# Layer-norm epilogue redistributed over engines: side sums transposed and stored with the residual, factors computed on GpSimd, rows normalised on ScalarE

A Trainium2 kernel in raw Bass, reviewed for correctness before it was run.

## The reference

~~~python
import numpy as np
import jax
import jax.numpy as jnp
def _softmax(x, axis=-1):
    return jax.nn.softmax(x, axis=axis)
def _gelu(x):
    return jax.nn.gelu(x, approximate=True)
def _silu(x):
    return jax.nn.silu(x)
def _sigmoid(x):
    return jax.nn.sigmoid(x)
def _layernorm(x, axis=-1, eps=1e-5):
    m = jnp.mean(x, axis=axis, keepdims=True)
    v = jnp.var(x, axis=axis, keepdims=True)
    return (x - m) / jnp.sqrt(v + eps)
def _scatter_add(tgt, idx, src, axis=0):
    return tgt.at[idx].add(src)
def _segment_sum(src, seg, n):
    return jax.ops.segment_sum(src, seg, n)
kernel_name = 'mk_adj_resnorm_d2_adj_128_ea44a4'
def setup_inputs(seed: int = 0):
    np.random.seed(seed)
    _w = jnp.asarray
    def _rec_inputs():
        import jax
        import jax.numpy as jnp
        _gk = jax.random.key(seed)
        x = -0.000929 + 1 * jax.random.normal(jax.random.fold_in(_gk, 1), (8192, 128), jnp.float32)
        _w = (1.0 + jnp.arange(8192, dtype=jnp.float32)) ** -0.5
        _w = _w / _w.mean()
        _pij = jnp.clip(0.000976562 * _w[:, None] * _w[None, :], 0.0, 1.0)
        _a = jax.random.uniform(jax.random.fold_in(_gk, 2), (8192, 8192)) < _pij
        _a = jnp.logical_or(_a, jnp.swapaxes(_a, -1, -2))
        _a = jnp.logical_or(_a, jnp.eye(8192, dtype=bool))
        _af = _a.astype(jnp.float32)
        _af = _af * jax.random.uniform(jax.random.fold_in(_gk, 3), (8192, 8192), jnp.float32, 0.05, 5.41998)
        adj = _af
        return x, adj
    x, adj = _rec_inputs()
    def _L0_gnn_setup():
        import jax, jax.numpy as jnp
        import numpy as np
        IN_F, OUT_F = (128, 128)
        R, LEV, N = (2, 2, 8192)
        JD = (R - 1) * LEV + 1
        key = jax.random.key(seed)
        ks = jax.random.split(key, 7)
        x = jax.random.normal(ks[0], (N, IN_F), dtype=jnp.float32)
        d_list = jax.random.uniform(ks[1], (JD, N), dtype=jnp.float32)
        U = jax.random.normal(ks[2], (N, N), dtype=jnp.float32)
        Vt = jax.random.normal(ks[3], (N, N), dtype=jnp.float32)
        bound = float(np.sqrt(6.0 / (IN_F + OUT_F)))
        weight = jax.random.uniform(ks[4], (IN_F, OUT_F), dtype=jnp.float32, minval=-bound, maxval=bound)
        filt = jax.random.uniform(ks[5], (JD, N), dtype=jnp.float32, minval=0.9, maxval=1.1)
        bias = jnp.zeros((OUT_F,), dtype=jnp.float32)
        return {'x': x, 'd_list': d_list, 'U': U, 'Vt': Vt, 'weight': weight, 'filt': filt, 'bias': bias}
    _L0_gnn_all = _L0_gnn_setup()
    _L0_gnn_in = {k: v for k, v in _L0_gnn_all.items() if k in ('d_list', 'weight', 'filt', 'bias', )}
    del _L0_gnn_all
    def _L1_gnn_setup():
        import jax, jax.numpy as jnp
        import numpy as np
        N, E, D = (8192, 8192, 128)
        key = jax.random.key(seed)
        k1, k2 = jax.random.split(key)
        X = jax.random.normal(k1, (N, D), dtype=jnp.float32)
        H = jax.random.uniform(k2, (N, E), dtype=jnp.float32)
        return {'X': X, 'H': H}
    _L1_gnn_all = _L1_gnn_setup()
    _L1_gnn_in = {k: v for k, v in _L1_gnn_all.items() if k in ()}
    del _L1_gnn_all
    return {
        "x": x,
        "adj": adj,
        "L0_gnn_d_list": _L0_gnn_in["d_list"],
        "L0_gnn_weight": _L0_gnn_in["weight"],
        "L0_gnn_filt": _L0_gnn_in["filt"],
        "L0_gnn_bias": _L0_gnn_in["bias"],
    }
def reference(x, adj, L0_gnn_d_list, L0_gnn_weight, L0_gnn_filt, L0_gnn_bias):
    import jax
    import jax.numpy as jnp
    def _L0_gnn_ref(x, d_list, U, Vt, weight, filt, bias):
        import jax, jax.numpy as jnp
        import numpy as np
        IN_F, OUT_F = (128, 128)
        R, LEV, N = (2, 2, 8192)
        JD = (R - 1) * LEV + 1
        xw = x @ weight
        Vxw = Vt @ xw
        scale = jnp.sum(d_list * filt * d_list, axis=0)
        out = U @ (scale[:, None] * Vxw)
        return out + bias
    def _L1_gnn_ref(X, H):
        import jax, jax.numpy as jnp
        import numpy as np
        N, E, D = (8192, 8192, 128)
        msg = jnp.matmul(H.T, X)
        inv_deg = 1.0 / H.sum(axis=0)
        inv_deg = jnp.where(jnp.isinf(inv_deg), 0.0, inv_deg)
        return msg * inv_deg[:, None]
    x = _layernorm(x + _L0_gnn_ref(x, L0_gnn_d_list, adj, adj, L0_gnn_weight, L0_gnn_filt, L0_gnn_bias), axis=-1)
    x = _layernorm(x + _L1_gnn_ref(x, adj), axis=-1)
    return x
_drawn_inputs = setup_inputs
def setup_inputs(seed=0):
    import zlib
    import numpy as np
    out = dict(_drawn_inputs(seed))
    spreads = {'L0_gnn_bias': (0.0, 0.1)}
    factors = {}
    for name, (base, spread) in spreads.items():
        noise = np.random.default_rng([zlib.crc32(name.encode()), seed]).standard_normal(out[name].shape)
        drawn = base * np.exp(spread * noise) if base else spread * noise
        out[name] = jnp.asarray(drawn.astype(out[name].dtype))
    for name, factor in factors.items():
        out[name] = (out[name] * factor).astype(out[name].dtype)
    return out
~~~

## The kernel before

This version passed the check below.

~~~python
from contextlib import ExitStack
import concourse.bass as bass
from concourse import mybir
F32 = mybir.dt.float32
F32R = mybir.dt.float32r
BF16 = mybir.dt.bfloat16
U32 = mybir.dt.uint32
ALU = mybir.AluOpType
ACT = mybir.ActivationFunctionType
AX = mybir.AxisListType
P = 128
CHUNK = 1024
BANK = 512
HALVES = CHUNK // BANK
TILES = CHUNK // P
PAIR = 2
UNITS = TILES // PAIR
UNIT = PAIR * CHUNK
LO_RING = 2
EPS = 1e-5
LARGEST_WITHOUT_INVERSE = 2.0 ** -128
def build(nc, x, xT, A, AT, d, filt, weight, bias, out):
    N = x.shape[0]
    NC = N // CHUNK
    T = N // P
    NR = d.shape[1]
    assert NC % 2 == 0 and NC >= 4
    A_units = A.rearrange("(j u two p) i -> j u p two i", u=UNITS, two=PAIR, p=P)
    AT_units = AT.rearrange("(j u two p) i -> j u p two i", u=UNITS, two=PAIR, p=P)
    x_chunks = x.rearrange("(c t p) f -> c p t f", t=TILES, p=P)
    out_chunks = out.rearrange("(c t p) f -> c p t f", t=TILES, p=P)
    def first_block(phase, I):
        if phase == 1:
            return NC * I
        if phase == 2:
            return NC * NC + NC * I - I * (I - 1) // 2
        return NC * NC + NC * (NC + 1) // 2 + NC * I
    with ExitStack() as ctx:
        def sb(name, shape, dt=F32):
            return ctx.enter_context(nc.sbuf_tensor(name, shape, dt))
        def sem(name):
            return ctx.enter_context(nc.semaphore(name))
        features = sb("features", [P, 2, N])
        partial = sb("partial", [P, N])
        raw = sb("raw", [P, UNITS, UNIT])
        hi = sb("hi", [P, UNITS, UNIT], F32R)
        lo = sb("lo", [P, LO_RING, UNIT], F32R)
        HB = TILES // 2 * P
        w_hi = sb("w_hi", [P, 2, 2, HB], F32R)
        w_lo = sb("w_lo", [P, 2, 2, HB], F32R)
        turn = sb("turn", [P, CHUNK])
        rows = sb("rows", [P, TILES, P])
        deg_parts = sb("deg_parts", [P, NC, T])
        inv_deg = sb("inv_deg", [P, T])
        no_inv = sb("no_inv", [P, T], U32)
        zero_col = sb("zero_col", [P, T])
        ones = sb("ones", [P, T])
        abs_deg = sb("abs_deg", [P, T])
        d_sb = sb("d_sb", [P, NR, T])
        filt_sb = sb("filt_sb", [P, NR, T])
        scale = sb("scale", [P, T])
        w_sb = sb("w_sb", [P, P])
        bias_sb = sb("bias_sb", [P, 1])
        ident = sb("ident", [P, P])
        zeros = sb("zeros", [P, BANK], BF16)
        stats = sb("stats", [P, TILES, 6])
        mean = sb("mean", [P, TILES])
        spread = sb("spread", [P, TILES])
        var = sb("var", [P, TILES])
        eps_sb = sb("eps_sb", [P, 1])
        std = sb("std", [P, TILES])
        rstd = sb("rstd", [P, TILES])
        newton = sb("newton", [P, TILES])
        main = [ctx.enter_context(nc.psum_tensor(f"main{p}", [P, HALVES, BANK], F32)) for p in range(2)]
        side = [ctx.enter_context(nc.psum_tensor(f"side{p}", [P, HALVES, BANK], F32)) for p in range(2)]
        xt_loaded = [sem(f"xt_loaded{c}") for c in range(NC)]
        small_loaded = sem("small_loaded")
        w_loaded = sem("w_loaded")
        consts_ready = sem("consts_ready")
        xw_summed = sem("xw_summed")
        xw_ready = sem("xw_ready")
        side_zeroed = sem("side_zeroed")
        scale_step = sem("scale_step")
        raw_loaded = [sem(f"raw_loaded{u}") for u in range(UNITS)]
        hi_ready = sem("hi_ready")
        lo_ready = sem("lo_ready")
        unit_done = sem("unit_done")
        w_hi_ready = sem("w_hi_ready")
        w_lo_ready = sem("w_lo_ready")
        turn_ready = sem("turn_ready")
        turned = sem("turned")
        released = sem("released")
        rows_moved = sem("rows_moved")
        norm_step = sem("norm_step")
        var_ready = sem("var_ready")
        std_ready = sem("std_ready")
        normed = sem("normed")
        deg_step = sem("deg_step")
        block = ctx.enter_context(nc.Block())
        def walk(eng, work, epilogue):
            def chunk1(I, par):
                first, _ = epilogue(1, I - 1, I - 1, 1 - par)
                work(1, I, I, NC * I, par, False, first)
                if not (isinstance(I, int) and I == NC - 1):
                    with eng.Fori(I + 1, NC) as J:
                        work(1, I, J, (NC - 1) * I + J, par, False, {})
                with eng.Fori(0, I) as J:
                    work(1, I, J, (NC - 1) * I + NC + J, par, True, {})
            work(1, 0, 0, 0, 0, False, {})
            with eng.Fori(1, NC) as J:
                work(1, 0, J, J, 0, False, {})
            with eng.Fori(0, NC // 2 - 1) as q:
                chunk1(2 * q + 1, 1)
                chunk1(2 * q + 2, 0)
            chunk1(NC - 1, 1)
            for I in range(NC):
                B = first_block(2, I)
                kind, chunk = (2, I - 1) if I else (1, NC - 1)
                first, second = epilogue(kind, chunk, NC + I - 1, (I + 1) % 2)
                work(2, I, I, B, I % 2, False, first)
                if I + 1 < NC:
                    work(2, I, I + 1, B + 1, I % 2, False, second)
                else:
                    for hook in second.values():
                        hook()
                if I + 2 < NC:
                    with eng.Fori(I + 2, NC) as J:
                        work(2, I, J, B - I + J, I % 2, False, {})
            def chunk3(I, par, kind):
                B = first_block(3, I)
                first, second = epilogue(kind, I - 1 if kind == 3 else NC - 1, 2 * NC + I - 1, 1 - par)
                work(3, I, 0, B, par, False, first)
                work(3, I, 1, B + 1, par, False, second)
                with eng.Fori(2, NC) as J:
                    work(3, I, J, B + J, par, False, {})
            chunk3(0, 0, 2)
            with eng.Fori(0, NC // 2 - 1) as q:
                chunk3(2 * q + 1, 1, 3)
                chunk3(2 * q + 2, 0, 3)
            chunk3(NC - 1, 1, 3)
            first, second = epilogue(3, NC - 1, 3 * NC - 1, 1)
            for hook in (*first.values(), *second.values()):
                hook()
        def is_first(B):
            return isinstance(B, int) and B == 0
        def operands(phase, dual):
            return slice(0, 2) if dual else slice(1, 2) if phase == 2 else slice(0, 1)
        @block.sync
        def _(sp):
            sp.dma_start(w_sb[:, :], weight).then_inc(w_loaded, 16)
            for c in range(NC):
                sp.dma_start(partial[:, c * CHUNK:(c + 1) * CHUNK],
                             xT[:, c * CHUNK:(c + 1) * CHUNK]).then_inc(xt_loaded[c], 16)
            def load(phase, I, J, B, par, dual, hooks):
                units = A_units if phase == 3 else AT_units
                for u in range(UNITS):
                    if not is_first(B):
                        sp.wait_ge(lo_ready, UNITS * B - UNITS + u + 1)
                    sp.dma_start(raw[:, u, :].rearrange("p (two i) -> p two i", two=PAIR),
                                 units[J, u, :, :, bass.ds(I * CHUNK, CHUNK)]).then_inc(raw_loaded[u], 16)
            walk(sp, load, lambda kind, chunk, m, par: ({}, {}))
        @block.gpsimd
        def _(pool):
            pool.memset(ident[:, :], 0.0).then_inc(consts_ready, 1)
            pool.wait_ge(consts_ready, 1)
            pool.affine_select(out=ident[:, :], in_=ident[:, :], compare_op=ALU.not_equal, fill=1.0,
                               base=0, pattern=[[-1, P]], channel_multiplier=1).then_inc(consts_ready, 1)
            pool.memset(zeros[:, :], 0.0).then_inc(consts_ready, 1)
            pool.memset(eps_sb[:, :], EPS).then_inc(consts_ready, 1)
            pool.memset(zero_col[:, :], 0.0).then_inc(consts_ready, 1)
            pool.memset(ones[:, :], 1.0).then_inc(consts_ready, 1)
            pool.dma_start(d_sb[:, :, :], d).then_inc(small_loaded, 16)
            pool.dma_start(filt_sb[:, :, :], filt).then_inc(small_loaded, 16)
            pool.dma_start(bias_sb[:, :], bias).then_inc(small_loaded, 16)
            pool.dma_start(rows[:, :, :], x_chunks[0]).then_inc(rows_moved, 16)
            with pool.Fori(1, NC) as c:
                pool.wait_ge(normed, c)
                pool.dma_start(rows[:, :, :], x_chunks[c]).then_inc(rows_moved, 16)
            with pool.Fori(0, NC) as c:
                pool.wait_ge(normed, c + NC + 1)
                pool.dma_start(out_chunks[c], rows[:, :, :]).then_inc(rows_moved, 16)
            pool.wait_ge(rows_moved, 32 * NC)
        @block.scalar
        def _(act):
            def split_features(phase, J, B, dual, half):
                ops = operands(phase, dual)
                if not is_first(B):
                    act.wait_ge(unit_done, UNITS * B - UNITS + 2 * half + 2)
                if dual:
                    act.wait_ge(released, J + 2)
                elif phase == 1:
                    act.wait_ge(xw_ready, NC)
                elif phase == 2:
                    act.wait_ge(released, J + 2)
                else:
                    act.wait_ge(normed, J + 1)
                act.activation(w_hi[:, half, ops, :],
                               features[:, ops, bass.ds(J * CHUNK + half * HB, HB)], ACT.Copy).then_inc(w_hi_ready, 1)
            def split(phase, I, J, B, par, dual, hooks):
                for u in range(UNITS):
                    act.wait_ge(raw_loaded[u], 16 * B + 16)
                    if not is_first(B):
                        act.wait_ge(unit_done, UNITS * B - UNITS + u + 1)
                    if phase == 1:
                        for k in range(PAIR):
                            part = slice(k * CHUNK, (k + 1) * CHUNK)
                            at = bass.ds(J * TILES + PAIR * u + k, 1)
                            done = act.activation(hi[:, u, part], raw[:, u, part], ACT.Copy,
                                                  accum_out=deg_parts[:, I, at])
                        done.then_inc(hi_ready, 1)
                    else:
                        act.activation(hi[:, u, :], raw[:, u, :], ACT.Copy).then_inc(hi_ready, 1)
                    if u % 2 == 0:
                        split_features(phase, J, B, dual, u // 2)
                    if u in hooks:
                        hooks[u]()
            def epilogue(kind, chunk, m, par):
                def copy_out():
                    if kind == 1:
                        act.wait_ge(unit_done, UNITS * NC * (m + 1))
                    else:
                        act.wait_ge(unit_done, UNITS * first_block(3, m - 2 * NC + 1))
                    act.wait_ge(turned, m + 1)
                    if kind == 1:
                        act.activation(partial[:, bass.ds(chunk * CHUNK, CHUNK)],
                                       side[par][:, :, :].rearrange("p h n -> p (h n)"), ACT.Copy)
                    act.activation(turn[:, :], main[par][:, :, :].rearrange("p h n -> p (h n)"),
                                   ACT.Copy).then_inc(turn_ready, 1)
                def deviation():
                    act.wait_ge(var_ready, m - NC + 1)
                    act.activation(std[:, :], var[:, :], ACT.Sqrt, bias=eps_sb[:, :]).then_inc(std_ready, 1)
                if kind == 1:
                    return {3: copy_out}, {}
                if kind == 2:
                    return {}, {2: deviation}
                return {3: copy_out}, {2: deviation}
            act.wait_ge(consts_ready, 6)
            for c in range(NC):
                act.wait_ge(xw_summed, c + 1)
                banks = (main[1], side[1])[c % 2]
                act.activation(features[:, 0, c * CHUNK:(c + 1) * CHUNK],
                               banks[:, :, :].rearrange("p h n -> p (h n)"), ACT.Copy).then_inc(xw_ready, 1)
            act.wait_ge(xw_ready, NC)
            act.sem_inc(released, 1)
            act.wait_ge(side_zeroed, 1)
            walk(act, split, epilogue)
        @block.vector
        def _(dve):
            def split_features(phase, J, B, dual, half):
                ops = operands(phase, dual)
                dve.wait_ge(w_hi_ready, 2 * B + half + 1)
                dve.tensor_tensor(w_lo[:, half, ops, :],
                                  features[:, ops, bass.ds(J * CHUNK + half * HB, HB)],
                                  w_hi[:, half, ops, :].bitcast(F32), ALU.subtract).then_inc(w_lo_ready, 1)
            def split(phase, I, J, B, par, dual, hooks):
                for u in range(UNITS):
                    if u % 2 == 0:
                        split_features(phase, J, B, dual, u // 2)
                    dve.wait_ge(hi_ready, UNITS * B + u + 1)
                    if not (is_first(B) and u < LO_RING):
                        dve.wait_ge(unit_done, UNITS * B + u + 1 - LO_RING)
                    dve.tensor_tensor(lo[:, u % LO_RING, :], raw[:, u, :], hi[:, u, :].bitcast(F32),
                                      ALU.subtract).then_inc(lo_ready, 1)
                    if u in hooks:
                        hooks[u]()
            def invert_degrees():
                deg = inv_deg[:, :]
                dve.tensor_reduce(deg, deg_parts[:, :, :].rearrange("p c t -> p t c"), AX.X,
                                  ALU.add).then_inc(deg_step, 1)
                dve.wait_ge(deg_step, 1)
                dve.scalar_tensor_tensor(out=abs_deg[:, :], in0=deg, scalar=-1.0, in1=deg, op0=ALU.mult,
                                         op1=ALU.max).then_inc(deg_step, 1)
                dve.wait_ge(deg_step, 2)
                dve.tensor_scalar(no_inv[:, :], abs_deg[:, :], LARGEST_WITHOUT_INVERSE, None,
                                  ALU.is_le).then_inc(deg_step, 1)
                dve.wait_ge(deg_step, 3)
                dve.copy_predicated(deg, no_inv[:, :], ones[:, :]).then_inc(deg_step, 1)
                dve.wait_ge(deg_step, 4)
                dve.reciprocal(inv_deg[:, :], deg).then_inc(deg_step, 1)
                dve.wait_ge(deg_step, 5)
                dve.copy_predicated(inv_deg[:, :], no_inv[:, :], zero_col[:, :]).then_inc(deg_step, 1)
                dve.wait_ge(deg_step, 6)
            norm_steps = 9
            def epilogue(kind, chunk, m, par):
                turned_rows = main[par][:, :, :].rearrange("p h (t f) -> p (h t) f", f=P)
                tiles = bass.ds(chunk * TILES, TILES)
                columns = bass.ds(chunk * CHUNK, CHUNK)
                def per_row(column):
                    return column[:, tiles].unsqueeze(2).to_broadcast([P, TILES, P])
                def scale_rows():
                    dve.wait_ge(turned, m + 2)
                    dve.tensor_tensor(features[:, 1, columns].rearrange("p (t f) -> p t f", f=P),
                                      turned_rows, per_row(scale), ALU.mult).then_inc(released, 1)
                def add_parts():
                    dve.wait_ge(unit_done, UNITS * first_block(2, chunk + 1))
                    dve.wait_ge(turned, m + 1)
                    dve.scalar_tensor_tensor(out=turn[:, :], in0=main[par][:, :, :].rearrange("p h n -> p (h n)"),
                                             scalar=bias_sb[:, 0:1], in1=partial[:, columns],
                                             op0=ALU.add, op1=ALU.add).then_inc(turn_ready, 1)
                def moments_of_rows():
                    step = norm_steps * (m - NC)
                    dve.wait_ge(turned, m + 2)
                    if kind == 2:
                        dve.wait_ge(rows_moved, 16 * (chunk + 1))
                        dve.tensor_tensor(rows[:, :, :], turned_rows, rows[:, :, :], ALU.add)\
                           .then_inc(released, 1)
                    else:
                        dve.wait_ge(rows_moved, 16 * (NC + chunk))
                        dve.tensor_tensor(rows[:, :, :], turned_rows, per_row(inv_deg), ALU.mult)\
                           .then_inc(released, 1)
                    dve.wait_ge(released, m + 2)
                    if kind == 3:
                        dve.tensor_tensor(rows[:, :, :], rows[:, :, :],
                                          features[:, 0, columns].rearrange("p (t f) -> p t f", f=P),
                                          ALU.add).then_inc(norm_step, 1)
                    else:
                        dve.sem_inc(norm_step, 1)
                    dve.wait_ge(norm_step, step + 1)
                    for t in range(TILES):
                        done = dve.bn_stats(stats[:, t, :], rows[:, t, :])
                    done.then_inc(norm_step, 1)
                    dve.wait_ge(norm_step, step + 2)
                    even, odd = stats[:, :, 0:3], stats[:, :, 3:6]
                    dve.tensor_tensor(mean[:, :], even[:, :, 1], odd[:, :, 1], ALU.add)
                    dve.tensor_tensor(spread[:, :], even[:, :, 1], odd[:, :, 1], ALU.subtract)
                    dve.tensor_tensor(var[:, :], even[:, :, 2], odd[:, :, 2], ALU.add).then_inc(norm_step, 1)
                    dve.wait_ge(norm_step, step + 3)
                    dve.tensor_scalar(mean[:, :], mean[:, :], 0.5, None, ALU.mult)
                    dve.scalar_tensor_tensor(out=spread[:, :], in0=spread[:, :], scalar=0.25, in1=spread[:, :],
                                             op0=ALU.mult, op1=ALU.mult).then_inc(norm_step, 1)
                    dve.wait_ge(norm_step, step + 4)
                    dve.scalar_tensor_tensor(out=var[:, :], in0=var[:, :], scalar=1.0 / P, in1=spread[:, :],
                                             op0=ALU.mult, op1=ALU.add).then_inc(var_ready, 1)
                def norm_rows():
                    step = norm_steps * (m - NC)
                    dve.wait_ge(std_ready, m - NC + 1)
                    dve.wait_ge(var_ready, m - NC + 1)
                    dve.reciprocal(rstd[:, :], std[:, :]).then_inc(norm_step, 1)
                    dve.wait_ge(norm_step, step + 5)
                    dve.tensor_tensor(newton[:, :], rstd[:, :], rstd[:, :], ALU.mult).then_inc(norm_step, 1)
                    dve.wait_ge(norm_step, step + 6)
                    dve.scalar_tensor_tensor(out=newton[:, :], in0=var[:, :], scalar=EPS, in1=newton[:, :],
                                             op0=ALU.add, op1=ALU.mult).then_inc(norm_step, 1)
                    dve.wait_ge(norm_step, step + 7)
                    dve.tensor_scalar(newton[:, :], newton[:, :], -0.5, 1.5, ALU.mult, ALU.add).then_inc(norm_step, 1)
                    dve.wait_ge(norm_step, step + 8)
                    dve.tensor_tensor(rstd[:, :], rstd[:, :], newton[:, :], ALU.mult).then_inc(norm_step, 1)
                    dve.wait_ge(norm_step, step + 9)
                    for t in range(TILES):
                        if kind == 2:
                            to = features[:, 0, bass.ds(chunk * CHUNK + t * P, P)]
                        else:
                            to = rows[:, t, :]
                        done = dve.tensor_scalar(to, rows[:, t, :], mean[:, t:t + 1], rstd[:, t:t + 1],
                                                 ALU.subtract, ALU.mult)
                    done.then_inc(normed, 1)
                    if kind == 2 and isinstance(chunk, int) and chunk == NC - 1:
                        invert_degrees()
                if kind == 1:
                    return {3: scale_rows}, {}
                if kind == 2:
                    return {1: add_parts, 3: moments_of_rows}, {3: norm_rows}
                return {3: moments_of_rows}, {3: norm_rows}
            dve.memset(side[0][:, :, :], 0.0).then_inc(side_zeroed, 1)
            dve.wait_ge(small_loaded, 48)
            dve.tensor_tensor(filt_sb[:, :, :], d_sb[:, :, :], filt_sb[:, :, :], ALU.mult).then_inc(scale_step, 1)
            dve.wait_ge(scale_step, 1)
            dve.tensor_tensor(filt_sb[:, :, :], filt_sb[:, :, :], d_sb[:, :, :], ALU.mult).then_inc(scale_step, 1)
            dve.wait_ge(scale_step, 2)
            dve.tensor_tensor(scale[:, :], filt_sb[:, 0, :], filt_sb[:, 1, :], ALU.add).then_inc(scale_step, 1)
            for r in range(2, NR):
                dve.wait_ge(scale_step, r + 1)
                dve.tensor_tensor(scale[:, :], scale[:, :], filt_sb[:, r, :], ALU.add).then_inc(scale_step, 1)
            dve.wait_ge(scale_step, NR + 1)
            dve.wait_ge(consts_ready, 6)
            walk(dve, split, epilogue)
        @block.tensor
        def _(pe):
            def multiply(phase, I, J, B, par, dual, hooks):
                into = (main[par], side[par])
                for u in range(UNITS):
                    half, base = u // 2, (u % 2) * PAIR * P
                    weights = [[w[:, half, op, base + k * P:base + (k + 1) * P] for k in range(PAIR)]
                               for w in (w_hi, w_lo) for op in range(2)]
                    start = u == 0 and hooks is not None and "start" in hooks
                    def add(tile, w, first):
                        for n, op in enumerate((0, 1) if dual else (1,) if phase == 2 else (0,)):
                            for k in range(PAIR):
                                for b in range(HALVES):
                                    done = pe.matmul(into[n][:, b, :], weights[2 * w + op][k],
                                                     tile[:, k * CHUNK + b * BANK:k * CHUNK + (b + 1) * BANK],
                                                     start=first and k == 0, stop=False, skip_group_check=True)
                        return done
                    if u % 2 == 0:
                        pe.wait_ge(w_lo_ready, 2 * B + half + 1)
                    pe.wait_ge(hi_ready, UNITS * B + u + 1)
                    add(hi[:, u, :], 0, start)
                    add(hi[:, u, :], 1, False)
                    pe.wait_ge(lo_ready, UNITS * B + u + 1)
                    add(lo[:, u % LO_RING, :], 0, False).then_inc(unit_done, 1)
                    if hooks and u in hooks:
                        hooks[u]()
            def work(phase, I, J, B, par, dual, hooks):
                first = (phase == 3 and isinstance(J, int) and J == 0) or (phase < 3 and J is I)
                if first:
                    n = NC * (phase - 1) + I
                    if not is_first(n):
                        pe.wait_ge(released, n)
                    if phase == 1 and not (isinstance(I, int) and I == 0):
                        for b in range(HALVES):
                            pe.matmul(side[par][:, b, :], zeros[:, 0:P], zeros[:, :], start=True, stop=False,
                                      skip_group_check=True)
                    hooks = {**hooks, "start": True}
                multiply(phase, I, J, B, par, dual, hooks)
            def epilogue(kind, chunk, m, par):
                def transpose():
                    pe.wait_ge(turn_ready, m + 1)
                    for h in range(HALVES):
                        for t in range(BANK // P):
                            done = pe.transpose(main[par][:, h, t * P:(t + 1) * P],
                                                turn[:, h * BANK + t * P:h * BANK + (t + 1) * P], ident[:, :])
                    done.then_inc(turned, 1)
                return {2: transpose}, {}
            pe.wait_ge(w_loaded, 16)
            pe.wait_ge(consts_ready, 6)
            for c in range(NC):
                pe.wait_ge(xt_loaded[c], 16)
                if c >= 2:
                    pe.wait_ge(xw_ready, c - 1)
                banks = (main[1], side[1])[c % 2]
                for t in range(TILES):
                    done = pe.matmul(banks[:, t * P // BANK, t * P % BANK:t * P % BANK + P],
                                     partial[:, c * CHUNK + t * P:c * CHUNK + (t + 1) * P], w_sb[:, :],
                                     start=True, stop=True, skip_group_check=True)
                done.then_inc(xw_summed, 1)
            pe.sem_inc(turned, 1)
            walk(pe, work, epilogue)
def kernel(x, adj, L0_gnn_d_list, L0_gnn_weight, L0_gnn_filt, L0_gnn_bias):
    import numpy as np
    import concourse.bacc as bacc
    from concourse.bass_utils import run_bass_kernel_spmd
    def by_row_tile(a):
        a = np.asarray(a)
        return np.ascontiguousarray(a.reshape(a.shape[0], -1, P).transpose(2, 0, 1))
    x, adj, bias = np.asarray(x), np.asarray(adj), np.asarray(L0_gnn_bias)
    arrays = {
        "x": np.ascontiguousarray(x),
        "xT": np.ascontiguousarray(x.T),
        "A": np.ascontiguousarray(adj),
        "AT": np.ascontiguousarray(adj.T),
        "d": by_row_tile(L0_gnn_d_list),
        "filt": by_row_tile(L0_gnn_filt),
        "weight": np.ascontiguousarray(np.asarray(L0_gnn_weight)),
        "bias": np.ascontiguousarray(bias.reshape(P, 1)),
    }
    nc = bacc.Bacc("TRN2", target_bir_lowering=False, num_devices=1)
    args = [nc.dram_tensor(name, a.shape, F32, kind="ExternalInput").ap() for name, a in arrays.items()]
    out = nc.dram_tensor("out", x.shape, F32, kind="ExternalOutput").ap()
    build(nc, *args, out)
    r = run_bass_kernel_spmd(nc, [arrays], core_ids=[0])
    return r.results[0]["out"]
~~~

## The change

The change takes epilogue work off VectorE. The partial sums in the `side` banks are now transposed at the end of each phase 1 chunk and stored in `partial` by rows, with the `x` residual already added. After that, a phase 2 epilogue is one biased copy, one transpose and one add. GpSimd turns the `bn_stats` output into `rstd` and `shift` using a power and one Newton step, and ScalarE applies `rstd * row + shift` with its scale and bias operands.

~~~diff
--- before.py
+++ after.py
@@ -63,21 +63,22 @@
         bias_sb = sb("bias_sb", [P, 1])
         ident = sb("ident", [P, P])
         zeros = sb("zeros", [P, BANK], BF16)
         stats = sb("stats", [P, TILES, 6])
-        mean = sb("mean", [P, TILES])
+        mean2 = sb("mean2", [P, TILES])
         spread = sb("spread", [P, TILES])
         var = sb("var", [P, TILES])
-        eps_sb = sb("eps_sb", [P, 1])
-        std = sb("std", [P, TILES])
         rstd = sb("rstd", [P, TILES])
         newton = sb("newton", [P, TILES])
+        factors = sb("factors", [P, 5, TILES])
+        shift = sb("shift", [P, TILES])
         main = [ctx.enter_context(nc.psum_tensor(f"main{p}", [P, HALVES, BANK], F32)) for p in range(2)]
         side = [ctx.enter_context(nc.psum_tensor(f"side{p}", [P, HALVES, BANK], F32)) for p in range(2)]
         xt_loaded = [sem(f"xt_loaded{c}") for c in range(NC)]
         small_loaded = sem("small_loaded")
         w_loaded = sem("w_loaded")
         consts_ready = sem("consts_ready")
+        CONSTS = 10
         xw_summed = sem("xw_summed")
         xw_ready = sem("xw_ready")
         side_zeroed = sem("side_zeroed")
         scale_step = sem("scale_step")
@@ -90,11 +91,15 @@
         turn_ready = sem("turn_ready")
         turned = sem("turned")
         released = sem("released")
         rows_moved = sem("rows_moved")
-        norm_step = sem("norm_step")
-        var_ready = sem("var_ready")
-        std_ready = sem("std_ready")
+        residual_added = sem("residual_added")
+        stats_ready = sem("stats_ready")
+        factor_step = sem("factor_step")
+        norm_ready = sem("norm_ready")
+        scaled = sem("scaled")
+        side_turn_ready = sem("side_turn_ready")
+        side_turned = sem("side_turned")
         normed = sem("normed")
         deg_step = sem("deg_step")
         block = ctx.enter_context(nc.Block())
         def walk(eng, work, epilogue):
@@ -165,19 +170,56 @@
             pool.wait_ge(consts_ready, 1)
             pool.affine_select(out=ident[:, :], in_=ident[:, :], compare_op=ALU.not_equal, fill=1.0,
                                base=0, pattern=[[-1, P]], channel_multiplier=1).then_inc(consts_ready, 1)
             pool.memset(zeros[:, :], 0.0).then_inc(consts_ready, 1)
-            pool.memset(eps_sb[:, :], EPS).then_inc(consts_ready, 1)
             pool.memset(zero_col[:, :], 0.0).then_inc(consts_ready, 1)
+            of = {}
+            for n, (name, value) in enumerate({"quarter": 0.25, "1/P": 1.0 / P, "eps": EPS, "-half": -0.5,
+                                               "1.5": 1.5}.items()):
+                of[name] = factors[:, n, :]
+                pool.memset(of[name], value).then_inc(consts_ready, 1)
             pool.memset(ones[:, :], 1.0).then_inc(consts_ready, 1)
+            pool.wait_ge(consts_ready, CONSTS)
             pool.dma_start(d_sb[:, :, :], d).then_inc(small_loaded, 16)
             pool.dma_start(filt_sb[:, :, :], filt).then_inc(small_loaded, 16)
             pool.dma_start(bias_sb[:, :], bias).then_inc(small_loaded, 16)
             pool.dma_start(rows[:, :, :], x_chunks[0]).then_inc(rows_moved, 16)
             with pool.Fori(1, NC) as c:
-                pool.wait_ge(normed, c)
+                pool.wait_ge(released, c + 1)
                 pool.dma_start(rows[:, :, :], x_chunks[c]).then_inc(rows_moved, 16)
+            def norm_factors(chunks):
+                even, odd = stats[:, :, 0:3], stats[:, :, 3:6]
+                pool.wait_ge(stats_ready, chunks + 1)
+                step = 9 * chunks
+                pool.tensor_tensor(mean2[:, :], even[:, :, 1], odd[:, :, 1], ALU.add)
+                pool.tensor_tensor(var[:, :], even[:, :, 2], odd[:, :, 2], ALU.add)
+                pool.tensor_tensor(spread[:, :], even[:, :, 1], odd[:, :, 1], ALU.subtract).then_inc(factor_step, 1)
+                pool.wait_ge(factor_step, step + 1)
+                pool.tensor_tensor(var[:, :], var[:, :], of["1/P"], ALU.mult)
+                pool.tensor_tensor(spread[:, :], spread[:, :], spread[:, :], ALU.mult).then_inc(factor_step, 1)
+                pool.wait_ge(factor_step, step + 2)
+                pool.tensor_tensor(var[:, :], var[:, :], of["eps"], ALU.add)
+                pool.tensor_tensor(spread[:, :], spread[:, :], of["quarter"], ALU.mult).then_inc(factor_step, 1)
+                pool.wait_ge(factor_step, step + 3)
+                pool.tensor_tensor(var[:, :], var[:, :], spread[:, :], ALU.add).then_inc(factor_step, 1)
+                pool.wait_ge(factor_step, step + 4)
+                pool.tensor_tensor(rstd[:, :], var[:, :], of["-half"], ALU.pow)
+                pool.tensor_tensor(spread[:, :], var[:, :], of["-half"], ALU.mult).then_inc(factor_step, 1)
+                pool.wait_ge(factor_step, step + 5)
+                pool.tensor_tensor(newton[:, :], rstd[:, :], rstd[:, :], ALU.mult).then_inc(factor_step, 1)
+                pool.wait_ge(factor_step, step + 6)
+                pool.tensor_tensor(newton[:, :], newton[:, :], spread[:, :], ALU.mult).then_inc(factor_step, 1)
+                pool.wait_ge(factor_step, step + 7)
+                pool.tensor_tensor(newton[:, :], newton[:, :], of["1.5"], ALU.add)
+                pool.tensor_tensor(mean2[:, :], mean2[:, :], of["-half"], ALU.mult).then_inc(factor_step, 1)
+                pool.wait_ge(factor_step, step + 8)
+                pool.tensor_tensor(rstd[:, :], rstd[:, :], newton[:, :], ALU.mult).then_inc(factor_step, 1)
+                pool.wait_ge(factor_step, step + 9)
+                pool.tensor_tensor(shift[:, :], mean2[:, :], rstd[:, :], ALU.mult).then_inc(norm_ready, 1)
             with pool.Fori(0, NC) as c:
+                norm_factors(c)
+            with pool.Fori(0, NC) as c:
+                norm_factors(c + NC)
                 pool.wait_ge(normed, c + NC + 1)
                 pool.dma_start(out_chunks[c], rows[:, :, :]).then_inc(rows_moved, 16)
             pool.wait_ge(rows_moved, 32 * NC)
         @block.scalar
@@ -186,13 +228,13 @@
                 ops = operands(phase, dual)
                 if not is_first(B):
                     act.wait_ge(unit_done, UNITS * B - UNITS + 2 * half + 2)
                 if dual:
-                    act.wait_ge(released, J + 2)
+                    act.wait_ge(scaled, J + 1)
                 elif phase == 1:
                     act.wait_ge(xw_ready, NC)
                 elif phase == 2:
-                    act.wait_ge(released, J + 2)
+                    act.wait_ge(scaled, J + 1)
                 else:
                     act.wait_ge(normed, J + 1)
                 act.activation(w_hi[:, half, ops, :],
                                features[:, ops, bass.ds(J * CHUNK + half * HB, HB)], ACT.Copy).then_inc(w_hi_ready, 1)
@@ -217,25 +259,33 @@
             def epilogue(kind, chunk, m, par):
                 def copy_out():
                     if kind == 1:
                         act.wait_ge(unit_done, UNITS * NC * (m + 1))
+                    elif kind == 2:
+                        act.wait_ge(unit_done, UNITS * first_block(2, chunk + 1))
                     else:
-                        act.wait_ge(unit_done, UNITS * first_block(3, m - 2 * NC + 1))
-                    act.wait_ge(turned, m + 1)
+                        act.wait_ge(unit_done, UNITS * first_block(3, chunk + 1))
+                    summed = main[par][:, :, :].rearrange("p h n -> p (h n)")
+                    if kind == 2:
+                        act.activation(turn[:, :], summed, ACT.Identity, bias=bias_sb[:, :]).then_inc(turn_ready, 1)
+                    else:
+                        act.activation(turn[:, :], summed, ACT.Copy).then_inc(turn_ready, 1)
                     if kind == 1:
-                        act.activation(partial[:, bass.ds(chunk * CHUNK, CHUNK)],
-                                       side[par][:, :, :].rearrange("p h n -> p (h n)"), ACT.Copy)
-                    act.activation(turn[:, :], main[par][:, :, :].rearrange("p h n -> p (h n)"),
-                                   ACT.Copy).then_inc(turn_ready, 1)
-                def deviation():
-                    act.wait_ge(var_ready, m - NC + 1)
-                    act.activation(std[:, :], var[:, :], ACT.Sqrt, bias=eps_sb[:, :]).then_inc(std_ready, 1)
-                if kind == 1:
-                    return {3: copy_out}, {}
-                if kind == 2:
-                    return {}, {2: deviation}
-                return {3: copy_out}, {2: deviation}
-            act.wait_ge(consts_ready, 6)
+                        act.wait_ge(turned, m + 1)
+                        act.activation(turn[:, :], side[par][:, :, :].rearrange("p h n -> p (h n)"),
+                                       ACT.Copy).then_inc(side_turn_ready, 1)
+                def norm_rows():
+                    act.wait_ge(norm_ready, m - NC + 1)
+                    for t in range(TILES):
+                        if kind == 2:
+                            to = features[:, 0, bass.ds(chunk * CHUNK + t * P, P)]
+                        else:
+                            to = rows[:, t, :]
+                        done = act.activation(to, rows[:, t, :], ACT.Identity, bias=shift[:, t:t + 1],
+                                              scale=rstd[:, t:t + 1])
+                    done.then_inc(normed, 1)
+                return {3: copy_out}, {} if kind == 1 else {3: norm_rows}
+            act.wait_ge(small_loaded, 48)
             for c in range(NC):
                 act.wait_ge(xw_summed, c + 1)
                 banks = (main[1], side[1])[c % 2]
                 act.activation(features[:, 0, c * CHUNK:(c + 1) * CHUNK],
@@ -279,89 +329,45 @@
                 dve.reciprocal(inv_deg[:, :], deg).then_inc(deg_step, 1)
                 dve.wait_ge(deg_step, 5)
                 dve.copy_predicated(inv_deg[:, :], no_inv[:, :], zero_col[:, :]).then_inc(deg_step, 1)
                 dve.wait_ge(deg_step, 6)
-            norm_steps = 9
             def epilogue(kind, chunk, m, par):
-                turned_rows = main[par][:, :, :].rearrange("p h (t f) -> p (h t) f", f=P)
+                def turned_rows(banks):
+                    return banks[par][:, :, :].rearrange("p h (t f) -> p (h t) f", f=P)
                 tiles = bass.ds(chunk * TILES, TILES)
                 columns = bass.ds(chunk * CHUNK, CHUNK)
                 def per_row(column):
                     return column[:, tiles].unsqueeze(2).to_broadcast([P, TILES, P])
-                def scale_rows():
-                    dve.wait_ge(turned, m + 2)
+                def keep_rows():
+                    dve.wait_ge(turned, m + 1)
                     dve.tensor_tensor(features[:, 1, columns].rearrange("p (t f) -> p t f", f=P),
-                                      turned_rows, per_row(scale), ALU.mult).then_inc(released, 1)
-                def add_parts():
-                    dve.wait_ge(unit_done, UNITS * first_block(2, chunk + 1))
+                                      turned_rows(main), per_row(scale), ALU.mult).then_inc(scaled, 1)
+                    dve.wait_ge(rows_moved, 16 * (chunk + 1))
+                    dve.wait_ge(side_turned, chunk + 1)
+                    dve.tensor_tensor(partial[:, columns].rearrange("p (t f) -> p t f", f=P),
+                                      turned_rows(side), rows[:, :, :], ALU.add).then_inc(released, 1)
+                def moments_of_rows():
                     dve.wait_ge(turned, m + 1)
-                    dve.scalar_tensor_tensor(out=turn[:, :], in0=main[par][:, :, :].rearrange("p h n -> p (h n)"),
-                                             scalar=bias_sb[:, 0:1], in1=partial[:, columns],
-                                             op0=ALU.add, op1=ALU.add).then_inc(turn_ready, 1)
-                def moments_of_rows():
-                    step = norm_steps * (m - NC)
-                    dve.wait_ge(turned, m + 2)
                     if kind == 2:
-                        dve.wait_ge(rows_moved, 16 * (chunk + 1))
-                        dve.tensor_tensor(rows[:, :, :], turned_rows, rows[:, :, :], ALU.add)\
-                           .then_inc(released, 1)
+                        dve.tensor_tensor(rows[:, :, :], turned_rows(main),
+                                          partial[:, columns].rearrange("p (t f) -> p t f", f=P),
+                                          ALU.add).then_inc(released, 1)
                     else:
                         dve.wait_ge(rows_moved, 16 * (NC + chunk))
-                        dve.tensor_tensor(rows[:, :, :], turned_rows, per_row(inv_deg), ALU.mult)\
+                        dve.tensor_tensor(rows[:, :, :], turned_rows(main), per_row(inv_deg), ALU.mult)\
                            .then_inc(released, 1)
                     dve.wait_ge(released, m + 2)
                     if kind == 3:
                         dve.tensor_tensor(rows[:, :, :], rows[:, :, :],
                                           features[:, 0, columns].rearrange("p (t f) -> p t f", f=P),
-                                          ALU.add).then_inc(norm_step, 1)
-                    else:
-                        dve.sem_inc(norm_step, 1)
-                    dve.wait_ge(norm_step, step + 1)
+                                          ALU.add).then_inc(residual_added, 1)
+                        dve.wait_ge(residual_added, chunk + 1)
                     for t in range(TILES):
                         done = dve.bn_stats(stats[:, t, :], rows[:, t, :])
-                    done.then_inc(norm_step, 1)
-                    dve.wait_ge(norm_step, step + 2)
-                    even, odd = stats[:, :, 0:3], stats[:, :, 3:6]
-                    dve.tensor_tensor(mean[:, :], even[:, :, 1], odd[:, :, 1], ALU.add)
-                    dve.tensor_tensor(spread[:, :], even[:, :, 1], odd[:, :, 1], ALU.subtract)
-                    dve.tensor_tensor(var[:, :], even[:, :, 2], odd[:, :, 2], ALU.add).then_inc(norm_step, 1)
-                    dve.wait_ge(norm_step, step + 3)
-                    dve.tensor_scalar(mean[:, :], mean[:, :], 0.5, None, ALU.mult)
-                    dve.scalar_tensor_tensor(out=spread[:, :], in0=spread[:, :], scalar=0.25, in1=spread[:, :],
-                                             op0=ALU.mult, op1=ALU.mult).then_inc(norm_step, 1)
-                    dve.wait_ge(norm_step, step + 4)
-                    dve.scalar_tensor_tensor(out=var[:, :], in0=var[:, :], scalar=1.0 / P, in1=spread[:, :],
-                                             op0=ALU.mult, op1=ALU.add).then_inc(var_ready, 1)
-                def norm_rows():
-                    step = norm_steps * (m - NC)
-                    dve.wait_ge(std_ready, m - NC + 1)
-                    dve.wait_ge(var_ready, m - NC + 1)
-                    dve.reciprocal(rstd[:, :], std[:, :]).then_inc(norm_step, 1)
-                    dve.wait_ge(norm_step, step + 5)
-                    dve.tensor_tensor(newton[:, :], rstd[:, :], rstd[:, :], ALU.mult).then_inc(norm_step, 1)
-                    dve.wait_ge(norm_step, step + 6)
-                    dve.scalar_tensor_tensor(out=newton[:, :], in0=var[:, :], scalar=EPS, in1=newton[:, :],
-                                             op0=ALU.add, op1=ALU.mult).then_inc(norm_step, 1)
-                    dve.wait_ge(norm_step, step + 7)
-                    dve.tensor_scalar(newton[:, :], newton[:, :], -0.5, 1.5, ALU.mult, ALU.add).then_inc(norm_step, 1)
-                    dve.wait_ge(norm_step, step + 8)
-                    dve.tensor_tensor(rstd[:, :], rstd[:, :], newton[:, :], ALU.mult).then_inc(norm_step, 1)
-                    dve.wait_ge(norm_step, step + 9)
-                    for t in range(TILES):
-                        if kind == 2:
-                            to = features[:, 0, bass.ds(chunk * CHUNK + t * P, P)]
-                        else:
-                            to = rows[:, t, :]
-                        done = dve.tensor_scalar(to, rows[:, t, :], mean[:, t:t + 1], rstd[:, t:t + 1],
-                                                 ALU.subtract, ALU.mult)
-                    done.then_inc(normed, 1)
+                    done.then_inc(stats_ready, 1)
                     if kind == 2 and isinstance(chunk, int) and chunk == NC - 1:
                         invert_degrees()
-                if kind == 1:
-                    return {3: scale_rows}, {}
-                if kind == 2:
-                    return {1: add_parts, 3: moments_of_rows}, {3: norm_rows}
-                return {3: moments_of_rows}, {3: norm_rows}
+                return {3: keep_rows if kind == 1 else moments_of_rows}, {}
             dve.memset(side[0][:, :, :], 0.0).then_inc(side_zeroed, 1)
             dve.wait_ge(small_loaded, 48)
             dve.tensor_tensor(filt_sb[:, :, :], d_sb[:, :, :], filt_sb[:, :, :], ALU.mult).then_inc(scale_step, 1)
             dve.wait_ge(scale_step, 1)
@@ -371,9 +377,9 @@
             for r in range(2, NR):
                 dve.wait_ge(scale_step, r + 1)
                 dve.tensor_tensor(scale[:, :], scale[:, :], filt_sb[:, r, :], ALU.add).then_inc(scale_step, 1)
             dve.wait_ge(scale_step, NR + 1)
-            dve.wait_ge(consts_ready, 6)
+            dve.wait_ge(consts_ready, CONSTS)
             walk(dve, split, epilogue)
         @block.tensor
         def _(pe):
             def multiply(phase, I, J, B, par, dual, hooks):
@@ -412,18 +418,23 @@
                                       skip_group_check=True)
                     hooks = {**hooks, "start": True}
                 multiply(phase, I, J, B, par, dual, hooks)
             def epilogue(kind, chunk, m, par):
-                def transpose():
-                    pe.wait_ge(turn_ready, m + 1)
+                def transpose(banks):
                     for h in range(HALVES):
                         for t in range(BANK // P):
-                            done = pe.transpose(main[par][:, h, t * P:(t + 1) * P],
+                            done = pe.transpose(banks[par][:, h, t * P:(t + 1) * P],
                                                 turn[:, h * BANK + t * P:h * BANK + (t + 1) * P], ident[:, :])
-                    done.then_inc(turned, 1)
-                return {2: transpose}, {}
+                    return done
+                def transpose_main():
+                    pe.wait_ge(turn_ready, m + 1)
+                    transpose(main).then_inc(turned, 1)
+                def transpose_side():
+                    pe.wait_ge(side_turn_ready, chunk + 1)
+                    transpose(side).then_inc(side_turned, 1)
+                return ({1: transpose_main, 3: transpose_side} if kind == 1 else {2: transpose_main}), {}
             pe.wait_ge(w_loaded, 16)
-            pe.wait_ge(consts_ready, 6)
+            pe.wait_ge(consts_ready, CONSTS)
             for c in range(NC):
                 pe.wait_ge(xt_loaded[c], 16)
                 if c >= 2:
                     pe.wait_ge(xw_ready, c - 1)
@@ -432,9 +443,8 @@
                     done = pe.matmul(banks[:, t * P // BANK, t * P % BANK:t * P % BANK + P],
                                      partial[:, c * CHUNK + t * P:c * CHUNK + (t + 1) * P], w_sb[:, :],
                                      start=True, stop=True, skip_group_check=True)
                 done.then_inc(xw_summed, 1)
-            pe.sem_inc(turned, 1)
             walk(pe, work, epilogue)
 def kernel(x, adj, L0_gnn_d_list, L0_gnn_weight, L0_gnn_filt, L0_gnn_bias):
     import numpy as np
     import concourse.bacc as bacc
~~~

## The check

The check is the build for the chip, then a run in the instruction-level simulator with its race detector on. The run must end, and the outputs must be finite and agree with the reference within bounds. The ways it can end:

A. it passes
B. a data race: two accesses to the same memory (SBUF, PSUM or DRAM) that nothing orders, a PSUM bank conflict among them
C. a semaphore race: a wait that different increments can meet, or an increment or clear that is not ordered with a wait and can change what the wait sees
D. deadlock or hang: instructions wait on each other for ever, whether the build finds the cycle, the simulator stops, or the run times out
E. NaN or inf turns up in an output or on the way
F. wrong values: finite, but they differ from the reference by more than the check allows
G. a read of memory that was never written or still holds another tile's data, or an access out of bounds
H. the build refuses the kernel: no space, an operand or instruction that the hardware rules do not allow, or a check of the builder such as low-precision accumulation
I. the chip stops the program with an error

## The review, before the run

With these inputs NC=8, TILES=8 and UNITS=4. Phase 2 starts at block 64, phase 3 at block 100, and the run ends after block 163.

**`turn` reuse.** This is the riskiest edit, because `copy_out` lost its wait on the previous transposes.
- For kind 1, the wait `UNITS * NC * (m + 1)` covers all of chunk m. PE issues `transpose_side` for m-1 in the first of that chunk's eight blocks, so in-order PE has finished it.
- The tightest kind 2 case is chunk 7, which has the single block 99. The transpose sits after u=2, and the wait for 400 units includes u=3 of that block.
- The second write of `turn` in kind 1 waits `turned, m + 1`. The initial `pe.sem_inc(turned, 1)` is gone, so m+1 now means this chunk's own transpose.

**Deadlock in kind 1.** PE stops after u=1 for `turn_ready`.
- ACT's hook after u=3 needs unit_done 4B. DVE's `lo` for u=3 needs 4B+2, which PE has already signalled.
- Everything PE needs for u=2 and u=3 is issued before the ACT and DVE hooks, so `transpose_side` is reached.
- `norm_rows` waits on DVE and then GpSimd work hooked one block earlier. For I=7 it runs directly after block 99. There is no cycle.

**PSUM.**
- `released` is 1 plus one per epilogue. PE's `released >= n` therefore means epilogues 0 to n-2 are done, and in `keep_rows` the increment sits on the later `side` read.
- ACT reads `side` while DVE reads `main`, and these are different banks.
- `side[0]` in chunk 0 comes from the memset behind `side_zeroed`. Later uses start with the zeros matmul.

**`scaled`.** It counts one per kind 1 chunk. ACT waits J+1, and the DVE read of `features[:, 1]` follows through `w_hi_ready`.

**`rows`.**
- The x load c waits `released, c + 1`, which is exactly the read of chunk c-1.
- `rows_moved` gates `keep_rows` and the output stage with 16*(chunk+1) and 16*(NC+chunk). Only one DMA is in flight at a time.
- The DVE write in the next `moments_of_rows` follows `turned`. That chains back through ACT's copy to ACT's earlier `norm_rows`, so no direct wait on `normed` is needed.

**`stats`, `rstd`, `shift`, `mean2`.** The next chunk's writes follow the same chain: `norm_ready`, ACT, `turn_ready`, `turned`, DVE, `stats_ready`.

**`partial`.** PE's reads of `xT` precede `turned`. The kind 2 read on DVE follows `turned`, which PE signals only after `released >= 9`.

**`features[:, 0]`.** ACT overwrites it from phase 2 on, after DVE's last phase 1 read. Phase 3 waits `normed, J + 1`.

**GpSimd counts.** There are nine `factor_step` increments per call against `step = 9 * chunks`. The constants are ident twice, zeros, zero_col, five factors and ones, which makes 10 = `CONSTS`. Some operations carry no increment, but a later one in the group does. The Trainium skill's GPSIMD Engine Reference says an instruction completes when all eight cores have finished, and that each core starts the next once its share is done. The later completion therefore covers the earlier operations. Every dependent read has a `factor_step` wait before it.

**Numerics.** Variance is M2/P + 0.25·d² + eps. The Newton factor is 1.5 - 0.5·var·rstd², and shift is -mean·rstd. All are right, and var is positive. Bias is added while features lie on partitions.

**Layouts.** Transposed `side`, `rows` and `partial` are all [p, t, f].

**SBUF.** The declared tensors come to about 212,500 bytes per partition, 128 more than before, counting small tensors in 32-byte slots. The Trainium skill's SBUF page gives about 208 KiB usable, or 212,992 bytes. It fits, narrowly.

**Least trusted.** `ALU.pow` in a GpSimd `tensor_tensor` is the weakest point, since no line here shows that the build accepts it. The SBUF margin and the detector's view of GpSimd completion come next.

A 82%, B 4%, C 2%, D 2%, E 1%, F 2%, G 1%, H 5%, I 1%.

Forecast: A

## The result

The version passed the check.

## An earlier try

An earlier version of this change deadlocked:

~~~text
DeadlockException: Deadlock detected!
simulate(): machine quiescent with 10 timeline(s) still parked — deadlock:
  core 0 I-1148: parked on SemWait { wait: SyncWait { sync_type: semaphore, id: 110, ant_name: Some("consts_ready"), wait_mode: sem_ge_imm, wait_value: Some(10), wait_reg: None }, receive_overhead_ns: 35 }
  core 0 I-1149: parked on DeviceAcquire { device: Engine { engine: Pool, component: WAIT_STAGE }, role: OTHER, parts: DeviceParts { mask: 65535, mode: 0 } }
  core 0 I-1290: parked on SemWait { wait: SyncWait { sync_type: semaphore, id: 108, ant_name: Some("small_loaded"), wait_mode: sem_ge_imm, wait_value: Some(48), wait_reg: None }, receive_overhead_ns: 4 }
  core 0 I-3445: parked on SemWait { wait: SyncWait { sync_type: semaphore, id: 108, ant_name: Some("small_loaded"), wait_mode: sem_ge_imm, wait_value: Some(48), wait_reg: None }, receive_overhead_ns: 7 }
  core 0 I-3447: parked on DeviceAcquire { device: Engine { engine: DVE, component: WAIT_STAGE }, role: OTHER, parts: DeviceParts { mask: 65535, mode: 0 } }
  core 0 I-3449: parked on DeviceAcquire { device: Engine { engine: DVE, component: WAIT_STAGE }, role: OTHER, parts: DeviceParts { mask: 65535, mode: 0 } }
[cut]
~~~

From that version to this one:

~~~diff
--- before.py
+++ after.py
@@ -177,8 +177,8 @@
                                                "1.5": 1.5}.items()):
                 of[name] = factors[:, n, :]
                 pool.memset(of[name], value).then_inc(consts_ready, 1)
+            pool.memset(ones[:, :], 1.0).then_inc(consts_ready, 1)
             pool.wait_ge(consts_ready, CONSTS)
-            pool.memset(ones[:, :], 1.0).then_inc(consts_ready, 1)
             pool.dma_start(d_sb[:, :, :], d).then_inc(small_loaded, 16)
             pool.dma_start(filt_sb[:, :, :], filt).then_inc(small_loaded, 16)
             pool.dma_start(bias_sb[:, :], bias).then_inc(small_loaded, 16)
~~~

## Which parts matter

Each of these was run through the same check:

- the change without its part at lines 177 to 194 (from `pool.wait_ge(normed, c)`) of the kernel before: deadlocked ("DeadlockException: Deadlock detected! / simulate(): machine quiescent with 5 timeline(s) still parked — deadlock: /   core 0 I-3677: parked on SemWait { wait: SyncWait { sync_type: semaphore, id: 127, ant_name: Some("rows_moved"), wait_mode: sem_ge_reg, wait_value: None, wait_reg: Some("DVE_tmp_3674") }, receive_overhead_ns: 11 }")

## Why

The pass covers the build, the values and the race detector together. Two runs show how narrow the GpSimd side is.

**Constants.** Before `pool.wait_ge(consts_ready, CONSTS)`, GpSimd now raises ident twice, zeros, zero_col, five factors and ones, which makes ten. In the earlier try the ones memset stood after that wait. Only nine increments came before it, and the tenth sat behind the waiter in the same queue. The printed deadlock has `consts_ready` parked at 10. The three small loads also come after the wait, so `small_loaded` never reached 48 for those that needed it. Moving one line cured that stall.

**The x loads.** `rows` is now used in phase 1, in `keep_rows`, so the reload is paced by `pool.wait_ge(released, c + 1)`. `released` is 1 from ACT plus one per epilogue, so c + 1 means that chunk c-1 has been added into `partial`.

The run without lines 177 to 194 goes back to `normed, c`. In code order, GpSimd issues `x_chunks[0]` and then, at c=1, waits for `normed` 1 before the second load. DVE reaches `keep_rows` for chunk 1 during phase 1 and needs `rows_moved` 32, with only 16 there. `normed` is raised only by ACT's `norm_rows`, which first appears in phase 2. ACT cannot get there, because PE needs DVE's `lo_ready` and ACT needs PE's `unit_done`. So DVE waits for GpSimd, GpSimd for ACT, and ACT through PE for DVE. The message names `rows_moved` on a DVE register, which fits. Chunk 1 comes from this count, since the message gives no value. The part left out also holds `norm_factors` and ACT's two waits on `scaled`, so the run does not isolate the wait line alone.

**`turn`.** It now carries two matrices in kind 1. The second write stands behind `act.wait_ge(turned, m + 1)`, so the main transposes have read it. With `pe.sem_inc(turned, 1)` gone, m + 1 is this chunk's own transpose. Had that increment stayed, the wait would pass one chunk early (not run).

The next chunk's first write relies on `unit_done`. For kind 2, chunk 7 waits for 4 × 100 = 400 units. The previous transposes come after u=2 of block 99, and unit 400 is u=3 of that block, later in PE's order. A wait one unit smaller would not reach past those transposes by itself, though ACT's `split` has already waited for 400 at u=3 of block 100 (not run).

**PSUM.** In `keep_rows`, `released` is raised on the later read, that of `side`. PE's `pe.wait_ge(released, n)` therefore protects both bank pairs. An increment on the `main` read would have let GpSimd reload `rows` before the addition into `partial` had read it (not run). ACT's operand wait moved to `scaled`, which is raised as soon as `features[:, 1]` is written.

**Statistics.** Each `norm_factors` call raises `factor_step` nine times, and `step = 9 * chunks` matches. Reuse of `stats`, `rstd` and `shift` is ordered by `norm_ready`, ACT's in-order `norm_rows` and `copy_out`, `turn_ready`, `turned`, DVE and `stats_ready`.

**Numbers.** `rstd` is (var + eps)^-0.5 with one Newton step, and `shift` is -mean × `rstd`. Bias is added before the transpose, while features lie on partitions, so a `[P, 1]` operand fits.

**Not settled.** No wait was tested alone. The accuracy of the power before its Newton step is not shown, only that the final values agree.

## On a chip

The pass does not show how a chip computes `ALU.pow` on GpSimd, and nothing shown covers it. GpSimd operations without an increment lean on a later one in the group. The Trainium skill's GPSIMD Engine Reference supports that where each core reads only its own partitions, as here, but no chip run is shown.

## The review in hindsight

The forecast was right. Two sound steps were the count "The x load c waits `released, c + 1`, which is exactly the read of chunk c-1" and the `turn` count at block 99. The run without the part that holds the new load wait deadlocks on `rows_moved`, which shows that the pacing of the `rows` loads was a place worth counting.

One step was too weak. "The constants are ident twice, zeros, zero_col, five factors and ones, which makes 10 = `CONSTS`" counts the increments in total. The earlier try also has ten in total and deadlocks, because one stands after the wait on the same engine. The step should have said that all ten precede `pool.wait_ge(consts_ready, CONSTS)`, which the line order shows. The probability left on `ALU.pow` being refused was reasonable, since nothing shown settled it before the run.

## What to carry to other kernels

When an engine waits on a semaphore that it raises itself, count, of its own increments, only those that stand before the wait in its order; a matching total is not enough. When a buffer's consumer moves to an earlier phase, move the wait that paces its refill to an event of that phase that follows the consumer's read, or the refill can wait on something behind the consumer. When an initial increment is removed, recount every wait on that semaphore.
